# A change to a kernel

A Trainium2 kernel in raw Bass. Each change is traced through the code before it is run; then its result is given, and at the end why.

## The inputs

From the reference program:

~~~python
kernel_name = 'mk_gnn_preln_d2_gnn_r32_90ce99'
~~~

The reference program's inputs, by name, type and shape:

~~~text
x: float32 [3125, 128]
src: int32 [53125]
dst: int32 [53125]
edge_attr_64: float32 [53125, 64]
edge_weight: float32 [53125]
L0_gnn_W_lin: float32 [128, 128]
L0_gnn_b_lin: float32 [128]
L0_gnn_W_edge: float32 [64, 128]
L0_gnn_b_edge: float32 [128]
L1_gnn_W1: float32 [128, 128]
L1_gnn_b1: float32 [128]
L1_gnn_W2: float32 [128, 128]
L1_gnn_b2: float32 [128]
~~~

## The kernel

This version passes the check below. Parts that the changes do not touch are left out, as marked.

~~~python
from contextlib import ExitStack
import concourse.bass as bass
from concourse import mybir
F32 = mybir.dt.float32
BF16 = mybir.dt.bfloat16
I32 = mybir.dt.int32
ALU = mybir.AluOpType
ACT = mybir.ActivationFunctionType
P = 128
BANK = 512
def build_graph_layers(nc, x, src, dst, edge_attr, edge_weight, W_lin, b_lin, W_edge, b_edge,
                       W1, b1, W2, b2, out):
    N, D = x.shape
    E, DE = edge_attr.shape
    T = -(-N // P)
    NP = T * P
    NR = N - (T - 1) * P
    C = -(-E // P)
    ER = E - (C - 1) * P
    K = 4
    PL = C // K
    LROW = K * P
    LR = E - (PL - 1) * LROW
    DX = DE + 2
    NB = -(-NP // BANK)
    EPS = 1e-5
    assert C % K == 0 and PL <= P and D == P and DX <= P
    TC = T + 1
# ... lines 29 to 37 left out
    wmat = nc.dram_tensor("wmat", [NP, NP], F32, kind="Internal").ap()
    with ExitStack() as ctx:
        def sb(name, shape, dt=F32):
            return ctx.enter_context(nc.sbuf_tensor(name, shape, dt))
        def sem(name):
            return ctx.enter_context(nc.semaphore(name))
        def psum(name, shape, dt=F32):
            return ctx.enter_context(nc.psum_tensor(name, shape, dt))
        x_sb = sb("x_sb", [P, T, D])
        z_sb = sb("z_sb", [P, T, D])
        sumT = sb("sumT", [P, NP])
        edge_buf = sb("edge_buf", [P, 2 * T * DX])
        edgeT = edge_buf[:, 0:NP]
# ... lines 51 to 53 left out
        wslot = arena[:, :].rearrange("p (k n) -> p k n", k=4)
# ... lines 55 to 63 left out
        edge_acc = sb("edge_acc", [P, T, DX])
# ... lines 65 to 68 left out
        hslot = sb("hslot", [P, 4, D])
# ... lines 70 to 84 left out
        parts = [scratch[:, q * (NP // 2):(q + 1) * (NP // 2)].bitcast(BF16) for q in range(2)]
# ... lines 86 to 89 left out
        before = sb("before", [P, C])
# ... lines 91 to 99 left out
        erow = sb("erow", [P, 2, DX])
        gath = sb("gath", [P, 2, D])
        msg = sb("msg", [P, 2, D])
        wl = sb("wl", [P, D])
        we = sb("we", [P, D])
        be = sb("be", [P, D])
        w1 = sb("w1", [P, D])
        w2 = sb("w2", [P, D])
        b1s = sb("b1s", [P, D])
        b2s = sb("b2s", [P, D])
        stats = sb("stats", [P, T, 6])
        mv = sb("mv", [P, T, 2])
        std = sb("std", [P, T])
        rstd = sb("rstd", [P, T])
# ... lines 114 to 119 stand in the diff
        x_in = sem("x_in")
        lists_in = sem("lists_in")
        weights_in = sem("weights_in")
        pads_set = sem("pads_set")
# ... lines 124 to 126 left out
        bias_sum = sem("bias_sum")
# ... lines 128 to 145 left out
        ln_std = sem("ln_std")
        z_ready = sem("z_ready")
# ... lines 148 to 164 left out
        edge_added = sem("edge_added")
        row_ready = sem("row_ready")
        parts_ready = sem("parts_ready")
        h_ready = sem("h_ready")
        row_summed = sem("row_summed")
        last_added = sem("last_added")
        last_taken = sem("last_taken")
        w_out = [sem(f"w_out{k}") for k in range(2)]
        w_stored = sem("w_stored")
        edge_t = sem("edge_t")
        w_in = [sem(f"w_in{k}") for k in range(4)]
        w_used = sem("w_used")
        sum_done = sem("sum_done")
# ... lines 178 to 183 stand in the diff
        out_done = sem("out_done")
        dve_chain = sem("dve_chain")
        pool_turn = sem("pool_turn")
        HALF = C // 2
        ZT = T // 2 + 1
        FIRST = 1
        ZL = T - 1 - FIRST * NSTG
        WEIGHED = range(2, TC, 3)
        BY_ACT = TC - len(WEIGHED)
        STORES = 4
        PIECES = [3, 5, 7, 9, 11, 13, 15, 17, 19, 21, 23, 24]
        PIECE = 6 * BANK // len(PIECES)
        def upper_half(ap):
# ... lines 197 to 202 stand in the diff
        def build_tiles(eng, body):
            for par in range(2):
                body(0, par)
            with eng.Fori(1, T // 2) as tt:
                for par in range(2):
                    body(tt, par)
            body(T // 2, 0)
        @block.sync
        def _(sp):
# ... lines 212 to 221 left out
            sp.dma_start(x_sb[:, 0:T - 1, :], x[0:(T - 1) * P, :].rearrange("(t p) f -> p t f", p=P)).then_inc(x_in, 16)
            sp.wait_ge(pads_set, 6)
            sp.dma_start(x_sb[0:NR, T - 1, :], x[(T - 1) * P:N, :]).then_inc(x_in, 16)
# ... lines 225 to 229 left out
            sp.dma_start(wl[:, :], W_lin).then_inc(weights_in, 16)
            sp.dma_start(w1[:, :], W1).then_inc(weights_in, 16)
            sp.dma_start(w2[:, :], W2).then_inc(weights_in, 16)
            sp.dma_start(we[0:DE, :], W_edge).then_inc(weights_in, 16)
            sp.dma_start(we[DE:DE + 1, :], b_lin.rearrange("(a d) -> a d", a=1)).then_inc(weights_in, 16)
            sp.dma_start(be[DE:DE + 1, :], b_edge.rearrange("(a d) -> a d", a=1)).then_inc(weights_in, 16)
            sp.dma_start(b1s[:, :], b1.rearrange("(a d) -> a d", a=1).broadcast_to([P, D])).then_inc(weights_in, 16)
            sp.dma_start(b2s[:, :], b2.rearrange("(a d) -> a d", a=1).broadcast_to([P, D])).then_inc(weights_in, 16)
            fast = sorted_fits(sp)
            with sp.If(fast):
                def stage_load(unit, k, last=False):
                    row = unit * (UNIT * P) + k * (STG * P)
                    if last:
# ... lines 243 to 245 left out
                        sp.dma_start(stage[0:ER, k, STG - 1, 0:DE], edge_attr[(C - 1) * P:E, :]).then_inc(stage_in[k], 16)
                    else:
                        sp.dma_start(stage[:, k, :, 0:DE],
                                     edge_attr[bass.ds(row, STG * P), :].rearrange("(c p) f -> p c f", p=P)).then_inc(stage_in[k], 16)
                    sp.dma_start(stage[:, k, :, DE:REC],
                                 metaX[:, bass.ds(unit * UNIT + k * STG, STG), :]).then_inc(stage_in[k], 16)
# ... lines 252 to 270 left out
                def load_records(t, par):
                    sp.wait_ge(diag_taken, t + 1)
                    at = records[bass.ds(t * (P * TC), P * TC), :].rearrange("(p j) r -> p j r", p=P)
# ... lines 274 to 276 left out
                with sp.Fori(0, (T - 3) // 2) as tt:
# ... lines 278 to 281 left out
                for k in range(NSTG):
                    sp.wait_ge(scattered[k], (UNITS - 1) * 16 * STG)
                    stage_load(UNITS - 1, k, last=(k == NSTG - 1))
                load_records(T - 3, (T - 3) % 2)
                for k in range(NSTG):
                    sp.wait_ge(scattered[k], UNITS * 16 * STG)
                for t in (T - 2, T - 1):
                    load_records(t, t % 2)
# ... lines 290 to 303 stand in the diff
                sp.wait_ge(gen_consts, 2)
                with sp.Fori(0, HALF - 1) as i:
                    for k in range(2):
                        sp.wait_ge(chunk_done, 2 * i + k + 1)
                        sp.dma_start(erow[:, k, 0:DE], edge_attr[bass.ds(i * (2 * P) + k * P, P), :]).then_inc(erow_in[k], 16)
                sp.wait_ge(chunk_done, C - 1)
                sp.dma_start(erow[:, 0, 0:DE], edge_attr[(C - 2) * P:(C - 1) * P, :]).then_inc(erow_in[0], 16)
                sp.wait_ge(chunk_done, C)
                sp.dma_start(erow[0:ER, 1, 0:DE], edge_attr[(C - 1) * P:E, :]).then_inc(erow_in[1], 16)
# ... lines 313 to 325 stand in the diff
            pool.memset(listI[:, 1, :], N - 1).then_inc(pads_set, 1)
            pool.memset(listF[:, 2, :], 0.0).then_inc(pads_set, 1)
            pool.iota(iotaF[:, :], [[1, P]], base=0, channel_multiplier=0,
                      allow_small_or_imprecise_dtypes=True).then_inc(pool_consts, 1)
# ... lines 330 to 332 left out
            pool.memset(x_sb[:, T - 1, :], 0.0).then_inc(pads_set, 1)
            pool.memset(we[:, :], 0.0).then_inc(pads_set, 1)
# ... lines 335 to 337 left out
            pool.memset(edge_acc[:, :, :], 0.0).then_inc(pool_consts, 1)
            fast = sorted_fits(pool)
            with pool.If(fast):
# ... lines 341 to 345 left out
                def scatter_units(first, end):
                    with pool.Fori(first, end) as n:
                        for k in range(NSTG):
                            pool.wait_ge(stage_in[k], n * 32 + 32)
                            pool.sem_inc(pool_turn, 1)
# ... lines 351 to 362 left out
            with pool.Else():
                pool.iota(iota_n, [[1, NP]], base=0, channel_multiplier=0,
                          allow_small_or_imprecise_dtypes=True).then_inc(gen_consts, 1)
                pool.memset(erow[:, :, :], 1.0).then_inc(gen_consts, 1)
                for r in range(3):
                    pool.wait_ge(table_out, 16 * (r + 1))
                    with pool.Fori(0, HALF) as i:
                        for k in range(2):
                            pool.wait_ge(idx_ready, 2 * i + k + 1 + r * C)
                            pool.wait_ge(msg_ready, 2 * i + k + 1 + r * C)
                            pool.sem_inc(pool_turn, 1)
                            pool.indirect_dma_start(
                                out=gath[:, k, :], out_offset=None, in_=table[:, :],
                                in_offset=bass.IndirectOffsetOnAxis(ap=slotI[:, k, :], axis=0)).then_inc(gath_in[k], 16)
        @block.scalar
# ... lines 378 to 386 stand in the diff
                def weigh(tt, u):
                    s, j = u % 4, u % TC
                    if j in WEIGHED:
                        return
                    act.wait_ge(ohd_ready, tt * (2 * TC) + u + 1)
                    act.activation(ohw[:, s, :], ohs[:, s, :], ACT.Copy,
                                   scale=rec[:, (u // TC) % 2, j, DE + 1:DE + 2]).then_inc(ohw_ready, 1)
                AHEAD = 2
                def take_last(t):
                    act.wait_ge(last_added, t)
                    act.activation(last_row[:, :], work[0][:, 3 * P:4 * P], ACT.Copy).then_inc(last_taken, 1)
                def store_row(tt, par, q):
                    if q == 0:
                        act.wait_ge(row_ready, tt * 2 + (par + 1))
                    cols = slice(q * NP // STORES, (q + 1) * NP // STORES)
                    act.dma_start(wmat[bass.ds(tt * (2 * P) + par * P, P), cols], rows[:, par, 1, cols]).then_inc(w_out[par], 16)
                def tile(tt, par):
                    t = tt * 2 + par
                    first = isinstance(tt, int) and tt == 0 and par == 0
                    before_ = (tt, 0) if par else (tt - 1, 1)
                    for j in range(TC):
# ... lines 408 to 410 left out
                        if j == 0:
                            act.wait_ge(row_summed, t + 1)
                            act.wait_ge(edge_added, t + 1)
                        if j % 4 == 2 and j // 4 < STORES and not first:
                            store_row(*before_, j // 4)
                        if j == TC - 1:
                            if not first:
                                act.wait_ge(w_out[1 - par], before_[0] * (16 * STORES) + 16 * STORES)
                            continue
                        act.wait_ge(built, tt * (2 * TC) + (u + 5))
                        if j == 4 and not first:
                            take_last(tt * 2 + par)
                        act.activation(rows[:, par, :, j * P:(j + 1) * P],
                                       work[j % 2][:, 0:2 * P].rearrange("p (m n) -> p m n", m=2), ACT.Copy)
                        act.activation(edge_row[:, par, j, :], work[j % 2][:, 2 * P:2 * P + DX], ACT.Copy).then_inc(evac, 1)
                for u in range(AHEAD):
                    weigh(0, u)
                build_tiles(act, tile)
                for q in range(STORES):
# ... lines 430 to 468 stand in the diff
            pe.wait_ge(pool_consts, 6)
            pe.wait_ge(lists_f, 2)
            for f in range(3):
                for k in range(K):
                    mm = pe.transpose(acc[:, f * BANK + k * PL:f * BANK + (k + 1) * PL],
                                      listF[0:PL, f, k * P:(k + 1) * P], ident[0:PL, 0:PL])
            mm.then_inc(lists_t, 1)
            pe.wait_ge(oh_src_ready, 1)
            tot = acc[0:T, 7 * BANK:7 * BANK + C]
            for j in range(T):
                mm = pe.matmul(tot, pick[:, T - 1 - j:2 * T - 1 - j], oh_src[:, j, :], start=(j == 0), stop=(j == T - 1))
            mm.then_inc(tot_done, 1)
            G = 5
            pairs = acc[0:G * T, 5 * BANK:5 * BANK + G * T].rearrange("p (c j) -> p c j", c=G)
            src_by_chunk = oh_src.rearrange("p j c -> p c j")
            def count_pairs(lo, hi):
                for q in range(lo, hi):
# ... lines 486 to 498 left out
            mm = pe.matmul(pairs[0:T, 0, :], oh_dst[:, (C - 1) * T:C * T], src_by_chunk[:, C - 1, :],
                           start=False, stop=True, skip_group_check=True)
            mm.then_inc(pairs_done, 1)
            pe.wait_ge(pairs_copied, 1)
            for g in range(G):
                mm = pe.matmul(acc[0:T, 4 * BANK:4 * BANK + T], ident[0:G * T, g * T:(g + 1) * T],
                               cnt[0:G * T, g * T:(g + 1) * T], start=(g == 0), stop=(g == G - 1))
            mm.then_inc(count_done, 1)
# ... lines 507 to 510 left out
            pe.matmul(acc[0:1, 6 * BANK + 64:6 * BANK + 65], bad[:, 2:3], ones_col[:, :], start=True, stop=True).then_inc(bad_done, 1)
            def clear_sums(n, bs):
                for lo, hi in bs:
                    pe.matmul(acc[0:n, lo:hi], zeros[:, 0:n], zeros[:, 0:hi - lo], start=True, stop=False,
                              skip_group_check=True)
            def chunk_sums(r):
                n = DX if r == 0 else P
                clear_sums(n, banks)
                with pe.Fori(0, HALF) as i:
                    for k in range(2):
                        if r == 0:
                            pe.wait_ge(erow_in[k], i * 16 + 16)
                            pe.wait_ge(ew_ready, 2 * i + k + 1)
                            lhs = erow[:, k, :]
                        else:
                            pe.wait_ge(msg_ready, 2 * i + k + 1 + (r - 1) * C + 2)
                            lhs = msg[:, k, :]
                        pe.wait_ge(oh_ready, 2 * i + k + 1 + r * C)
                        for lo, hi in banks:
                            mm = pe.matmul(acc[0:n, lo:hi], lhs, onehot[:, k, lo:hi], start=False, stop=False,
                                           skip_group_check=True)
                        mm.then_inc(chunk_done, 1)
                if r >= 2:
                    for t in range(T):
                        mm = pe.matmul(acc[:, t * P:(t + 1) * P], z_sb[:, t, :], ident[:, :], start=False,
                                       stop=False, skip_group_check=True)
                else:
# ... lines 538 to 543 stand in the diff
                pe.sem_inc(row_summed, 2)
                clear_sums(P, banks[:6])
                pe.wait_ge(parts_ready, 1)
                def sum_piece(t, par, lo, hi, out):
                    for q in range(3):
                        mm = pe.matmul(out, parts[q][:, bass.ds(t * P, P)], upper_half(rows[:, par, 0, lo:hi]),
                                       start=(q == 0 and lo == 6 * BANK), stop=(q == 2 and lo == 6 * BANK),
                                       skip_group_check=True)
                    return mm
                def sum_row(t, par, n):
                    if n == 0:
                        pe.wait_ge(row_ready, t + 1)
                    lo = n * PIECE
                    return sum_piece(t, par, lo, lo + PIECE, acc[:, lo:lo + PIECE])
                def sum_row_last(t, par):
                    return sum_piece(t, par, 6 * BANK, NP, work[0][:, 3 * P:4 * P])
                def chunk(tt, par, j):
# ... lines 561 to 575 left out
                    pe.matmul(b[:, 0:P], upper_half(ohd[:, s, :]), upper_half(ohs[:, s, :]), start=True, stop=True,
                              skip_group_check=True)
                    pe.matmul(b[:, P:2 * P], ohd[:, s, :], ohw[:, s, :], start=True, stop=(j < TC - 1),
                              skip_group_check=True)
                    if j == TC - 1:
                        pe.matmul(b[:, P:2 * P], identB[:, :], identB[:, :], start=False, stop=True, skip_group_check=True)
                    pe.matmul(b[:, 2 * P:2 * P + DX], ohs[:, s, :], rec[:, par, j, 0:DX], start=True, stop=True,
                              skip_group_check=True).then_inc(built, 1)
                def tile(tt, par):
                    for j in range(TC):
                        chunk(tt, par, j)
                        if j in PIECES and not (isinstance(tt, int) and tt == 0 and par == 0):
                            mm = sum_row(tt * 2 + (par - 1), 1 - par, PIECES.index(j))
                            if j == PIECES[-1]:
                                mm.then_inc(row_summed, 1)
                build_tiles(pe, tile)
                for n in range(len(PIECES)):
                    sum_row(T - 1, 0, n)
# ... lines 594 to 654 stand in the diff
            def link(ins):
                chain[0] += 1
                ins.then_inc(dve_chain, 1)
# ... lines 658 to 675 stand in the diff
            dve.tensor_scalar(triB[:, :], iotaF[:, :], pcol[:, :], None, ALU.is_gt)
            dve.tensor_scalar(pick[:, :], iotaF[:, 0:2 * T - 1], float(T - 1), None, ALU.is_equal)
            dve.tensor_scalar(spread[:, :, :], iotaF[0:T, 0:T].unsqueeze(2).broadcast_to([T, T, P]), pcol[0:T, :], None,
                              ALU.is_equal)
            dve.tensor_scalar(upto[:, :], iotaF[0:T, 0:T], pcol[0:T, :], None, ALU.is_ge)
            dve.tensor_scalar(sel[:, :], pcol[:, :], float(DE + 1), None, ALU.is_equal)
            dve.tensor_scalar(iotaD[:, :], iotaF[:, :], 1.0, None, ALU.add).then_inc(consts, 1)
# ... lines 683 to 686 left out
            for f in range(3):
                last = dve.tensor_copy(metaP[:, f, :].rearrange("p (l k) -> p l k", k=K),
                                       acc[:, f * BANK:f * BANK + K * PL].rearrange("p (k l) -> p l k", k=K))
            link(last)
            S_HI, D_HI, WR, POS, S_LO, D_LO = range(6)
            for f in range(2):
                last = dve.tensor_copy(ti[:, f, :], metaP[:, f, :])
# ... lines 694 to 701 left out
            for j in range(T):
                last = dve.tensor_scalar(oh_src[:, j, :], shiB[:, :], float(j), None, ALU.is_equal)
            last.then_inc(oh_src_ready, 1)
            for t in range(T):
                last = dve.tensor_scalar(oh_dst.rearrange("p (c t) -> p c t", t=T)[:, :, t], dhiB[:, :], float(t), None, ALU.is_equal)
            last.then_inc(oh_dst_ready, 1)
            earlier = [before[:, :], tf[:, S_LO, :]]
            for e in earlier:
                last = dve.memset(e, 0.0)
# ... lines 711 to 721 left out
            for j in range(T):
# ... lines 723 to 725 left out
                last = dve.copy_predicated(earlier[j % 2], oh_src[:, j, :].bitcast(mybir.dt.uint16),
                                           acc[:, (j % 4) * BANK:(j % 4) * BANK + C])
                last.then_inc(rank_taken, 1)
# ... lines 729 to 751 left out
            G = 5
            dve.wait_ge(pairs_done, 1)
            dve.tensor_copy(cnt[0:G * T, :], acc[0:G * T, 5 * BANK:5 * BANK + G * T]).then_inc(pairs_copied, 1)
# ... lines 755 to 759 left out
            dve.tensor_reduce(rowsum[:, :], acc[0:T, 4 * BANK:4 * BANK + T], mybir.AxisListType.X, ALU.add).then_inc(rowsum_ready, 1)
            link(dve.scalar_tensor_tensor(out=cnt[0:T, 0:T], in0=ident[0:T, 0:T], scalar=-float(P),
                                          in1=acc[0:T, 4 * BANK:4 * BANK + T], op0=ALU.mult, op1=ALU.add))
            link(dve.tensor_reduce(bad[0:T, 1:2], cnt[0:T, 0:T], mybir.AxisListType.X, ALU.max))
            link(dve.tensor_scalar(bad[0:T, 1:2], bad[0:T, 1:2], -float(P), 0.0, ALU.add, ALU.max))
            link(dve.tensor_tensor(bad[:, 2:3], bad[:, 0:1], bad[:, 1:2], ALU.add))
            dve.wait_ge(cum_done, 1)
            link(dve.memset(unitI[:, :], FIRST))
            link(dve.tensor_scalar(unitF[:, :], acc[0:1, 6 * BANK:6 * BANK + T], float(UNIT * P - 1),
                                   float(FIRST * UNIT * P), ALU.add, ALU.max))
# ... lines 770 to 772 left out
            link(dve.tensor_scalar(unitI[:, T + 1:T + 2], unitI[:, ZT:ZT + 1], 1, 0, ALU.subtract, ALU.max))
            dve.tensor_scalar(unitF[:, 0:1], unitI[:, T - 3:T - 2], float(UNITS - 2), None, ALU.is_gt)
            link(dve.tensor_scalar(unitF[:, 1:2], unitI[:, T - 2:T - 1], float(UNITS - 1), None, ALU.is_gt))
            for k in range(2):
                link(dve.tensor_tensor(bad[0:1, 2:3], bad[0:1, 2:3], unitF[:, k:k + 1], ALU.add))
            dve.tensor_tensor(bad[:, 2:3], bad[:, 2:3], bad[:, 3:4], ALU.add).then_inc(bad_ready, 1)
# ... lines 779 to 785 stand in the diff
            def take_slots(n, i, k):
                dve.tensor_copy(slotF[:, k, :], metaP[:, :, bass.ds(2 * i + k, 1)].rearrange("p f a -> p (f a)")).then_inc(ew_ready, 1)
            def one_hot(k):
                dve.tensor_scalar(onehot[:, k, :], iota_n, slotF[:, k, 0:1], None, ALU.is_equal).then_inc(oh_ready, 1)
            def weigh_rows(r):
                with dve.Fori(0, HALF) as i:
                    for k in range(2):
                        n = 2 * i + k + 1
                        dve.wait_ge(chunk_done, n + (r + 1) * C)
                        take_slots(n, i, k)
                        dve.tensor_copy(slotI[:, k, :], metaP[:, 1, bass.ds(2 * i + k, 1)]).then_inc(idx_ready, 1)
                        dve.wait_ge(ew_ready, n + (r + 1) * C)
                        one_hot(k)
                        dve.wait_ge(gath_in[k], i * 16 + 16 + r * HALF * 16)
                        dve.tensor_scalar(msg[:, k, :], gath[:, k, :], ones_col[:, :] if r == 0 else slotF[:, k, 2:3],
                                          None, ALU.mult).then_inc(msg_ready, 1)
            fast = sorted_fits(dve)
            with dve.If(fast):
                dve.memset(sumT[:, 6 * BANK:NP], 0.0)
                dve.wait_ge(z_ready, 1)
                rowsF = z_sb[:, :, :].rearrange("p t f -> p (t f)")
                for q in range(2):
                    link(dve.tensor_copy(parts[q], rowsF))
                    link(dve.tensor_tensor(rowsF, rowsF, parts[q], ALU.subtract))
                dve.tensor_copy(parts[2], rowsF).then_inc(parts_ready, 1)
                dve.sem_inc(diag_taken, 2)
                dve.sem_inc(edge_added, 2)
                dve.sem_inc(last_added, 1)
                def one_hots(tt, u):
                    par, j, s = (u // TC) % 2, u % TC, u % 4
# ... lines 816 to 819 left out
                    dve.tensor_scalar(ohd[:, s, :], iotaD[:, :], r[:, DE + 3:DE + 4], None, ALU.is_equal)
                    ins = dve.tensor_scalar(ohs[:, s, :], iotaF[:, :], r[:, DE + 2:DE + 3], None, ALU.is_equal)
                    if j in WEIGHED:
                        ins = dve.tensor_scalar(ohw[:, s, :], iotaF[:, :], r[:, DE + 2:DE + 3], r[:, DE + 1:DE + 2],
                                                ALU.is_equal, ALU.mult)
                    ins.then_inc(ohd_ready, 1)
                AHEAD = 3
                def tile(tt, par):
                    t = tt * 2 + par
                    for j in range(TC):
                        u = par * TC + j
                        first = isinstance(tt, int) and tt == 0 and par == 0
# ... lines 832 to 842 left out
                    dve.tensor_tensor(dst_, dst_, b[:, 0:2 * P].rearrange("p (m n) -> p m n", m=2),
                                      ALU.add).then_inc(row_ready, 1)
                    at = edge_acc[:, bass.ds(t, 1), :].rearrange("p a f -> p (a f)")
                    dve.wait_ge(edge_added, t + 2)
                    dve.tensor_tensor(at, at, b[:, 2 * P:2 * P + DX], ALU.add).then_inc(diag_taken, 1)
                def add_edges(t, par, second):
                    part = slice(T // 2, T) if second else slice(0, T // 2)
                    if not second:
                        dve.wait_ge(diag_taken, t + 3)
                    ins = dve.tensor_tensor(edge_acc[:, part, :], edge_acc[:, part, :], edge_row[:, par, part, :], ALU.add)
                    if second:
                        ins.then_inc(edge_added, 1)
                def add_last(t):
                    dve.wait_ge(last_taken, t + 1)
                    dve.tensor_tensor(sumT[:, 6 * BANK:NP], sumT[:, 6 * BANK:NP], last_row[:, :],
                                      ALU.add).then_inc(last_added, 1)
                for u in range(AHEAD):
                    one_hots(0, u)
# ... lines 861 to 866 stand in the diff
                dve.wait_ge(gen_consts, 2)
                with dve.Fori(0, HALF) as i:
                    for k in range(2):
                        dve.wait_ge(chunk_done, 2 * i + k + 1)
                        take_slots(0, i, k)
                        dve.tensor_copy(erow[:, k, DE + 1:DX], metaP[:, 2, bass.ds(2 * i + k, 1)])
                        dve.wait_ge(ew_ready, 2 * i + k + 1)
# ... lines 874 to 907 stand in the diff
    import numpy as _np
    import concourse.bacc as _bacc
    from concourse import mybir as _mybir
# ... lines 911 to 921 left out
~~~

## The check

Each version is built for the chip and then run in the instruction-level simulator with its race detector on. The run must end, and the outputs must be finite and agree with the reference within bounds. A version can fail by a data race, a semaphore race, a deadlock, NaN or inf, wrong values, a read of memory that it has not written, or a refusal by the build. The simulator fills memory that was never written with NaN and refuses most reads of bytes that still belong to an earlier tile.

## Change 1, to the kernel above

~~~diff
--- before.py
+++ after.py
@@ -114,6 +114,7 @@
         deg = sb("deg", [P, T])
         degpos = sb("degpos", [P, T])
         dinv = sb("dinv", [P, T])
+        coef = sb("coef", [P, 2, T])
         sel = sb("sel", [P, 1])
         acc = psum("acc", [P, 8 * BANK])
         work = [acc[:, (6 + q) * BANK:(7 + q) * BANK] for q in range(2)]
@@ -178,6 +179,10 @@
         sum_copied = sem("sum_copied")
         deg_done = sem("deg_done")
         proj_done = sem("proj_done")
+        proj_read = sem("proj_read")
+        stats_taken = sem("stats_taken")
+        coef_ready = sem("coef_ready")
+        z_bank = sem("z_bank")
         deg_safe = sem("deg_safe")
         deg_sqrt = sem("deg_sqrt")
         out_ready = sem("out_ready")
@@ -197,6 +202,17 @@
             return ap.bitcast(BF16).rearrange("p (n h) -> p n h", h=2)[:, :, 1]
         banks = [(b * BANK, min(NP, (b + 1) * BANK)) for b in range(NB)]
         block = ctx.enter_context(nc.Block())
+        def group(g):
+            return range(4 * g, min(T, 4 * g + 4))
+        def weight_tiles(eng, body):
+            body(0, 0)
+            with eng.Fori(0, (T - 5) // 4) as q:
+                for c in range(1, 5):
+                    body(q, c)
+            for c in range((T - 5) // 4 * 4 + 1, T):
+                body(0, c)
+        def slot_of(r, c):
+            return (c + r * T) % 4
         def sorted_fits(eng):
             eng.wait_ge(flag_ready, 1)
             return eng.value_load(flagI[0:1, 0:1], min_val=0, max_val=1)
@@ -290,14 +306,11 @@
                 sp.wait_ge(w_stored, 1)
                 sp.wait_ge(sum_done, 1)
                 for r in range(2):
-                    if r:
-                        sp.wait_ge(w_used, T + 4)
-                    with sp.Fori(0, T // 4) as q:
-                        for k in range(4):
-                            sp.wait_ge(w_used, q * 4 + (k + 1 + r * T))
-                            sp.dma_start(wslot[:, k, :], wmat[bass.ds(q * (4 * P) + k * P, P), :]).then_inc(w_in[k], 16)
-                    sp.wait_ge(w_used, (r + 1) * T)
-                    sp.dma_start(wslot[:, 0, :], wmat[(T - 1) * P:T * P, :]).then_inc(w_in[0], 16)
+                    def load_weights(q, c):
+                        k = slot_of(r, c)
+                        sp.wait_ge(w_used, q * 4 + (c + 1 + r * T))
+                        sp.dma_start(wslot[:, k, :], wmat[bass.ds(q * (4 * P) + c * P, P), :]).then_inc(w_in[k], 16)
+                    weight_tiles(sp, load_weights)
             with sp.Else():
                 for z, n in zip(zeros_out, (ZT, ZL - ZT)):
                     sp.wait_ge(z, 16 * n)
@@ -313,13 +326,17 @@
                 for r in range(3):
                     sp.wait_ge(z_ready, r + 1)
                     if r:
-                        sp.wait_ge(sum_done, r + 1)
+                        sp.wait_ge(sum_done, (r + 1) * NB)
                     sp.dma_start(table.rearrange("(t p) f -> p t f", p=P), z_sb[:, :, :]).then_inc(table_out, 16)
                     sp.wait_ge(table_out, 16 * (r + 1))
-            sp.wait_ge(out_ready, 1)
-            sp.dma_start(out[0:(T - 1) * P, :].rearrange("(t p) f -> p t f", p=P), z_sb[:, 0:T - 1, :]).then_inc(out_done, 16)
-            sp.dma_start(out[(T - 1) * P:N, :], z_sb[0:NR, T - 1, :]).then_inc(out_done, 16)
-            sp.wait_ge(out_done, 32)
+            for g in range(NB):
+                sp.wait_ge(out_ready, g + 1)
+                lo, hi = group(g)[0], group(g)[-1] + 1
+                if hi == T:
+                    sp.dma_start(out[(T - 1) * P:N, :], z_sb[0:NR, T - 1, :]).then_inc(out_done, 16)
+                else:
+                    sp.dma_start(out[lo * P:hi * P, :].rearrange("(t p) f -> p t f", p=P), z_sb[:, lo:hi, :]).then_inc(out_done, 16)
+            sp.wait_ge(out_done, 16 * NB)
         @block.gpsimd
         def _(pool):
             pool.memset(listI[:, 0, :], -1).then_inc(pads_set, 1)
@@ -378,9 +395,9 @@
         def _(act):
             act.wait_ge(ln_var, 1)
             act.activation(std[:, :], std[:, :], ACT.Sqrt).then_inc(ln_std, 1)
-            def copy_sums(done, dstT, n):
-                act.wait_ge(sum_done, done)
-                for lo, hi in banks:
+            def copy_sums(r, dstT, n):
+                for b, (lo, hi) in enumerate(banks):
+                    act.wait_ge(sum_done, r * NB + b + 1)
                     act.activation(dstT[0:n, lo:hi], acc[0:n, lo:hi], ACT.Copy).then_inc(sum_copied, 1)
             fast = sorted_fits(act)
             with act.If(fast):
@@ -430,39 +447,41 @@
                     store_row(T // 2, 0, q)
                 act.wait_ge(row_summed, T + 2)
                 take_last(T)
-                copy_g0 = 6
                 act.wait_ge(sum_done, 1)
-                for lo, hi in banks[:copy_g0]:
-                    act.activation(sumT[:, lo:hi], acc[:, lo:hi], ACT.Copy).then_inc(sum_copied, 1)
-                act.wait_ge(w_out[0], 16 * STORES * (T // 2 + 1))
-                act.sem_inc(w_stored, 1)
-                for g in range(-(-T // 4)):
-                    n = min(4, T - 4 * g)
+                for g, (lo, hi) in enumerate(banks):
+                    if g < NB - 1:
+                        act.activation(sumT[:, lo:hi], acc[:, lo:hi], ACT.Copy).then_inc(sum_copied, 1)
                     act.wait_ge(edge_t, g + 1)
-                    act.activation(edgeT[0:DX, g * BANK:g * BANK + n * P], work[g % 2][0:DX, 0:n * P],
-                                   ACT.Copy).then_inc(sum_copied, 1)
-                act.sem_inc(sum_copied, 2 * NB - copy_g0 - -(-T // 4))
+                    act.activation(edgeT[0:DX, lo:hi], work[g % 2][0:DX, 0:hi - lo], ACT.Copy).then_inc(sum_copied, 1)
+                    if g == 1:
+                        act.wait_ge(w_out[0], 16 * STORES * (T // 2 + 1))
+                        act.sem_inc(w_stored, 1)
+                act.sem_inc(sum_copied, 1)
             with act.Else():
-                copy_sums(1, edgeT, DX)
-                copy_sums(2, sumT, P)
+                copy_sums(0, edgeT, DX)
+                copy_sums(1, sumT, P)
             act.wait_ge(deg_safe, 1)
             act.activation(degpos[:, :], deg[:, :], ACT.Sqrt).then_inc(deg_sqrt, 1)
             act.wait_ge(ln_var, 2)
             act.activation(std[:, :], std[:, :], ACT.Sqrt).then_inc(ln_std, 1)
             for r in range(2):
                 with act.If(fast):
-                    act.wait_ge(z_ready, r + 2)
-                    if r:
-                        act.wait_ge(w_used, T + 4)
-                    def copy_z(t, k, n):
-                        act.wait_ge(w_used, n)
-                        act.activation(hslot[:, k, :], z_sb[:, bass.ds(t, 1), :].rearrange("p a f -> p (a f)"),
-                                       ACT.Copy).then_inc(h_ready, 1)
-                    with act.Fori(0, T // 4) as q:
-                        for k in range(4):
-                            copy_z(q * 4 + k, k, q * 4 + (k + 1 + r * T))
-                    copy_z(T - 1, 0, (r + 1) * T)
-                copy_sums(3 + r, sumT, P)
+                    def scale_rows(q, c):
+                        k, t = slot_of(r, c), q * 4 + c
+                        act.wait_ge(w_used, t + (1 + r * T))
+                        if r == 0:
+                            act.activation(hslot[:, k, :], row_of(x_sb, t), ACT.Relu, bias=coef[:, 1, bass.ds(t, 1)],
+                                           scale=coef[:, 0, bass.ds(t, 1)]).then_inc(h_ready, 1)
+                        else:
+                            act.wait_ge(z_bank, q + (c // 4 + 1))
+                            act.activation(hslot[:, k, :], row_of(z_sb, t), ACT.Relu,
+                                           scale=dinv[:, bass.ds(t, 1)]).then_inc(h_ready, 1)
+                    def row_of(a, t):
+                        return a[:, bass.ds(t, 1), :].rearrange("p a f -> p (a f)")
+                    if r == 0:
+                        act.wait_ge(coef_ready, 1)
+                    weight_tiles(act, scale_rows)
+                copy_sums(2 + r, sumT, P)
         @block.tensor
         def _(pe):
             pe.wait_ge(consts, 1)
@@ -538,6 +557,15 @@
                     mm = pe.matmul(acc[0:n, NP - P:NP], zeros[:, 0:n], zeros[:, 0:P], start=False, stop=False,
                                    skip_group_check=True)
                 mm.then_inc(sum_done, 1)
+                pe.wait_ge(sum_done, r * NB + 1)
+                pe.sem_inc(sum_done, NB - 1)
+            def project(r, g):
+                for t in group(g):
+                    cols = slice(t * P, (t + 1) * P)
+                    mm = pe.matmul(acc[:, cols], sumT[:, cols], (wl, w1, w2)[r][:, :], start=True, stop=(r > 0))
+                    if r == 0:
+                        mm = pe.matmul(acc[:, cols], edgeT[0:DX, cols], we[0:DX, :], start=False, stop=True)
+                mm.then_inc(proj_done, 1)
             fast = sorted_fits(pe)
             with pe.If(fast):
                 pe.sem_inc(built, 4)
@@ -594,61 +622,65 @@
                 pe.wait_ge(evac, T * T)
                 sum_row_last(T - 1, 0).then_inc(row_summed, 1)
                 pe.wait_ge(row_summed, T + 2)
-                pe.sem_inc(sum_done, 1)
-                pe.wait_ge(edge_added, T + 2)
-                for g in range(-(-T // 4)):
-                    if g == 0:
-                        pe.wait_ge(last_added, T + 1)
+                pe.sem_inc(sum_done, 2 * NB)
+                pe.sem_inc(w_used, 4)
+                pe.wait_ge(weights_in, 16 * 8)
+                pe.wait_ge(bias_sum, 1)
+                def turn_edges(g):
                     if g >= 2:
-                        pe.wait_ge(sum_copied, 6 + g - 1)
-                    for t in range(4 * g, min(T, 4 * g + 4)):
+                        pe.wait_ge(sum_copied, 2 * g - 2)
+                    for t in group(g):
                         mm = pe.transpose(work[g % 2][0:DX, (t % 4) * P:(t % 4 + 1) * P], edge_acc[:, t, :], ident[:, :])
                     mm.then_inc(edge_t, 1)
-                pe.wait_ge(edge_t, -(-T // 4))
-                pe.sem_inc(sum_done, 1)
+                pe.wait_ge(edge_added, T + 2)
+                pe.wait_ge(last_added, T + 1)
+                turn_edges(0)
+                for g in range(NB):
+                    if g + 1 < NB:
+                        turn_edges(g + 1)
+                    pe.wait_ge(sum_copied, min(2 * g + 2, 2 * NB - 1))
+                    project(0, g)
             with pe.Else():
                 chunk_sums(0)
                 pe.wait_ge(sum_copied, NB)
                 chunk_sums(1)
-            pe.wait_ge(sum_copied, 2 * NB)
-            for t in range(T):
-                mm = pe.matmul(acc[:, 7 * BANK + t:7 * BANK + t + 1], edgeT[0:DX, t * P:(t + 1) * P], sel[0:DX, :],
-                               start=True, stop=True)
-            mm.then_inc(deg_done, 1)
-            pe.wait_ge(weights_in, 16 * 8)
-            pe.wait_ge(bias_sum, 1)
-            for r in range(3):
-                if r:
+                pe.wait_ge(sum_copied, 2 * NB)
+                for t in range(T):
+                    mm = pe.matmul(acc[:, 7 * BANK + t:7 * BANK + t + 1], edgeT[0:DX, t * P:(t + 1) * P], sel[0:DX, :],
+                                   start=True, stop=True)
+                mm.then_inc(deg_done, 1)
+                pe.wait_ge(weights_in, 16 * 8)
+                pe.wait_ge(bias_sum, 1)
+                for g in range(NB):
+                    project(0, g)
+            for r in range(1, 3):
+                with pe.If(fast):
+                    def weigh_tile(q, c):
+                        k, t = slot_of(r - 1, c), q * 4 + c
+                        before_ = (r - 1) * len(range(k, T, 4))
+                        pe.wait_ge(w_in[k], q * 16 + 16 * (c // 4 + 1 + before_))
+                        pe.wait_ge(h_ready, t + (1 + (r - 1) * T))
+                        for b, (lo, hi) in enumerate(banks):
+                            first = isinstance(q, int) and t == 0
+                            if first:
+                                pe.wait_ge(proj_read, (r - 1) * NB + b + 1)
+                            mm = pe.matmul(acc[:, lo:hi], hslot[:, k, :], wslot[:, k, lo:hi], start=first,
+                                           stop=False, skip_group_check=True)
+                            if isinstance(q, int) and t == T - 1:
+                                mm.then_inc(sum_done, 1)
+                        if not (isinstance(q, int) and t == T - 1):
+                            mm.then_inc(w_used, 1)
+                        else:
+                            pe.wait_ge(sum_done, (r + 2) * NB)
+                            pe.sem_inc(w_used, 1)
+                    weight_tiles(pe, weigh_tile)
+                with pe.Else():
+                    pe.wait_ge(proj_read, r * NB)
                     pe.wait_ge(z_ready, r + 1)
-                    with pe.If(fast):
-                        if r == 1:
-                            pe.sem_inc(w_used, 4)
-                        clear_sums(P, banks)
-                        def w_tile(k, w_at, h_at):
-                            pe.wait_ge(w_in[k], w_at)
-                            pe.wait_ge(h_ready, h_at)
-                            for lo, hi in banks:
-                                mm = pe.matmul(acc[:, lo:hi], hslot[:, k, :], wslot[:, k, lo:hi], start=False,
-                                               stop=False, skip_group_check=True)
-                            return mm
-                        with pe.Fori(0, T // 4) as q:
-                            for k in range(4):
-                                w_tile(k, q * 16 + (16 + (r - 1) * 16 * (T // 4 + (k == 0))),
-                                       q * 4 + (k + 1 + (r - 1) * T)).then_inc(w_used, 1)
-                        mm = w_tile(0, 16 * r * (T // 4 + 1), r * T)
-                        mm.then_inc(w_used, 1)
-                        pe.wait_ge(w_used, r * T + 4)
-                        pe.sem_inc(sum_done, 1)
-                    with pe.Else():
-                        chunk_sums(r + 1)
-                    pe.wait_ge(sum_copied, (r + 2) * NB)
-                w = (wl, w1, w2)[r]
-                for t in range(T):
-                    cols = slice(t * P, (t + 1) * P)
-                    mm = pe.matmul(acc[:, cols], sumT[:, cols], w[:, :], start=True, stop=(r > 0))
-                    if r == 0:
-                        mm = pe.matmul(acc[:, cols], edgeT[0:DX, cols], we[0:DX, :], start=False, stop=True)
-                mm.then_inc(proj_done, 1)
+                    chunk_sums(r + 1)
+                for g in range(NB):
+                    pe.wait_ge(sum_copied, (r + 1) * NB + g + 1)
+                    project(r, g)
         @block.vector
         def _(dve):
             chain = [0]
@@ -658,18 +690,8 @@
                 dve.wait_ge(dve_chain, chain[0])
             def wide(col):
                 return col.unsqueeze(2).broadcast_to([P, T, D])
-            def layer_norm_relu(r):
-                for t in range(T):
-                    last = dve.bn_stats(stats[:, t, :], x_sb[:, t, :])
-                link(last)
-                for t in range(T):
-                    last = dve.bn_aggr(mv[:, t, :], stats[:, t, :])
-                link(last)
+            def variances():
                 dve.tensor_scalar(std[:, :], mv[:, :, 1], EPS, None, ALU.add).then_inc(ln_var, 1)
-                dve.wait_ge(ln_std, r + 1)
-                link(dve.reciprocal(rstd[:, :], std[:, :]))
-                link(dve.tensor_tensor(z_sb[:, :, :], x_sb[:, :, :], wide(mv[:, :, 0]), ALU.subtract))
-                link(dve.tensor_tensor(z_sb[:, :, :], z_sb[:, :, :], wide(rstd[:, :]), ALU.mult))
             dve.wait_ge(pool_consts, 2)
             dve.tensor_scalar(ident[:, :], iotaF[:, :], pcol[:, :], None, ALU.is_equal)
             dve.tensor_scalar(identB[:, :], iotaF[:, :], pcol[:, :], None, ALU.is_equal)
@@ -779,7 +801,17 @@
             dve.wait_ge(bad_done, 1)
             dve.tensor_scalar(flagI[:, :], acc[0:1, 6 * BANK + 64:6 * BANK + 65], 0.0, None, ALU.is_equal).then_inc(flag_ready, 1)
             dve.wait_ge(x_in, 32)
-            layer_norm_relu(0)
+            for t in range(T):
+                last = dve.bn_stats(stats[:, t, :], x_sb[:, t, :])
+            link(last)
+            for t in range(T):
+                last = dve.bn_aggr(mv[:, t, :], stats[:, t, :])
+            link(last)
+            variances()
+            dve.wait_ge(ln_std, 1)
+            link(dve.reciprocal(rstd[:, :], std[:, :]))
+            link(dve.tensor_tensor(z_sb[:, :, :], x_sb[:, :, :], wide(mv[:, :, 0]), ALU.subtract))
+            link(dve.tensor_tensor(z_sb[:, :, :], z_sb[:, :, :], wide(rstd[:, :]), ALU.mult))
             dve.tensor_scalar(z_sb[:, :, :], z_sb[:, :, :], 0.0, None, ALU.max).then_inc(z_ready, 1)
             dve.wait_ge(weights_in, 16 * 8)
             dve.tensor_tensor(we[DE:DE + 1, :], we[DE:DE + 1, :], be[DE:DE + 1, :], ALU.add).then_inc(bias_sum, 1)
@@ -861,6 +893,8 @@
                 build_tiles(dve, tile)
                 for second in range(2):
                     add_edges(T - 1, 0, second)
+                dve.wait_ge(edge_added, T + 2)
+                link(dve.tensor_scalar(deg[:, :], edge_acc[:, :, DE + 1], 1.0, None, ALU.add))
                 add_last(T - 1)
             with dve.Else():
                 dve.sem_inc(chunk_done, 2)
@@ -874,34 +908,66 @@
                         one_hot(k)
                 dve.sem_inc(msg_ready, 2)
                 weigh_rows(0)
-            dve.wait_ge(deg_done, 1)
-            link(dve.tensor_scalar(deg[:, :], acc[:, 7 * BANK:7 * BANK + T], 1.0, None, ALU.add))
+                dve.wait_ge(deg_done, 1)
+                link(dve.tensor_scalar(deg[:, :], acc[:, 7 * BANK:7 * BANK + T], 1.0, None, ALU.add))
             link(dve.tensor_scalar(dinv[:, :], deg[:, :], 0.0, None, ALU.is_gt))
             dve.tensor_scalar(deg[:, :], deg[:, :], 1e-30, None, ALU.max).then_inc(deg_safe, 1)
+            def proj(g):
+                lo, hi = banks[g]
+                return acc[:, lo:hi].rearrange("p (t f) -> p t f", f=D)
+            def of(a, g):
+                return a[:, group(g)[0]:group(g)[-1] + 1, :]
+            for g in range(NB + 1):
+                if g < NB:
+                    dve.wait_ge(proj_done, g + 1)
+                    dve.scalar_tensor_tensor(out=of(x_sb, g), in0=proj(g), scalar=0.0, in1=of(x_sb, g),
+                                             op0=ALU.max, op1=ALU.add).then_inc(proj_read, 1)
+                if g:
+                    dve.wait_ge(proj_read, g)
+                    for t in group(g - 1):
+                        last = dve.bn_stats(stats[:, t, :], x_sb[:, t, :])
+                    last.then_inc(stats_taken, 1)
+                if g > 1:
+                    dve.wait_ge(stats_taken, g - 1)
+                    for t in group(g - 2):
+                        dve.bn_aggr(mv[:, t, :], stats[:, t, :])
+            dve.wait_ge(stats_taken, NB)
+            for t in group(NB - 1):
+                last = dve.bn_aggr(mv[:, t, :], stats[:, t, :])
+            link(last)
+            variances()
             dve.wait_ge(deg_sqrt, 1)
             link(dve.reciprocal(degpos[:, :], degpos[:, :]))
             link(dve.tensor_tensor(dinv[:, :], dinv[:, :], degpos[:, :], ALU.mult))
-            for r in range(3):
-                if r:
-                    with dve.If(1 - fast):
-                        weigh_rows(r)
-                dve.wait_ge(proj_done, r + 1)
-                proj = acc[:, 0:NP].rearrange("p (t f) -> p t f", f=D)
-                if r == 0:
-                    link(dve.scalar_tensor_tensor(out=x_sb[:, :, :], in0=proj, scalar=0.0, in1=x_sb[:, :, :],
-                                                  op0=ALU.max, op1=ALU.add))
-                    layer_norm_relu(1)
-                    link(dve.tensor_scalar(z_sb[:, :, :], z_sb[:, :, :], 0.0, None, ALU.max))
-                    dve.tensor_tensor(z_sb[:, :, :], z_sb[:, :, :], wide(dinv[:, :]), ALU.mult).then_inc(z_ready, 1)
-                    continue
-                bias = (b1s, b2s)[r - 1][:, :].unsqueeze(1).broadcast_to([P, T, D])
-                link(dve.tensor_tensor(z_sb[:, :, :], proj, wide(dinv[:, :]), ALU.mult))
-                link(dve.tensor_tensor(z_sb[:, :, :], z_sb[:, :, :], bias, ALU.add))
-                if r == 1:
-                    link(dve.tensor_scalar(z_sb[:, :, :], z_sb[:, :, :], 0.0, None, ALU.max))
-                    dve.tensor_tensor(z_sb[:, :, :], z_sb[:, :, :], wide(dinv[:, :]), ALU.mult).then_inc(z_ready, 1)
-                else:
-                    dve.tensor_tensor(z_sb[:, :, :], z_sb[:, :, :], x_sb[:, :, :], ALU.add).then_inc(out_ready, 1)
+            dve.wait_ge(ln_std, 2)
+            link(dve.reciprocal(rstd[:, :], std[:, :]))
+            link(dve.tensor_tensor(coef[:, 0, :], rstd[:, :], dinv[:, :], ALU.mult))
+            dve.scalar_tensor_tensor(out=coef[:, 1, :], in0=mv[:, :, 0], scalar=-1.0, in1=coef[:, 0, :],
+                                     op0=ALU.mult, op1=ALU.mult).then_inc(coef_ready, 1)
+            with dve.If(1 - fast):
+                dve.wait_ge(coef_ready, 1)
+                link(dve.tensor_tensor(z_sb[:, :, :], x_sb[:, :, :], wide(coef[:, 0, :]), ALU.mult))
+                link(dve.tensor_tensor(z_sb[:, :, :], z_sb[:, :, :], wide(coef[:, 1, :]), ALU.add))
+                dve.tensor_scalar(z_sb[:, :, :], z_sb[:, :, :], 0.0, None, ALU.max).then_inc(z_ready, 1)
+                weigh_rows(1)
+            bias = (b1s[:, :].unsqueeze(1).broadcast_to([P, T, D]), b2s[:, :].unsqueeze(1).broadcast_to([P, T, D]))
+            def scale_back(r, g):
+                dve.wait_ge(proj_done, r * NB + g + 1)
+                dve.tensor_tensor(of(z_sb, g), proj(g), dinv[:, group(g)[0]:group(g)[-1] + 1].unsqueeze(2)
+                                  .broadcast_to([P, len(group(g)), D]), ALU.mult).then_inc(proj_read, 1)
+                dve.wait_ge(proj_read, r * NB + g + 1)
+            for g in range(NB):
+                scale_back(1, g)
+                dve.tensor_tensor(of(z_sb, g), of(z_sb, g), of(bias[0], g), ALU.add).then_inc(z_bank, 1)
+            with dve.If(1 - fast):
+                dve.wait_ge(z_bank, NB)
+                link(dve.tensor_scalar(z_sb[:, :, :], z_sb[:, :, :], 0.0, None, ALU.max))
+                dve.tensor_tensor(z_sb[:, :, :], z_sb[:, :, :], wide(dinv[:, :]), ALU.mult).then_inc(z_ready, 1)
+                weigh_rows(2)
+            link(dve.tensor_tensor(x_sb[:, :, :], x_sb[:, :, :], bias[1], ALU.add))
+            for g in range(NB):
+                scale_back(2, g)
+                dve.tensor_tensor(of(z_sb, g), of(z_sb, g), of(x_sb, g), ALU.add).then_inc(out_ready, 1)
 _INS = ['x', 'src', 'dst', 'edge_attr_64', 'edge_weight', 'L0_gnn_W_lin', 'L0_gnn_b_lin', 'L0_gnn_W_edge',
         'L0_gnn_b_edge', 'L1_gnn_W1', 'L1_gnn_b1', 'L1_gnn_W2', 'L1_gnn_b2']
 def kernel(**inputs):
~~~

### Trace

1. Hunks in order.
- `coef` added, 2·T fp32 per partition.
- Semaphores `proj_read`, `stats_taken`, `coef_ready`, `z_bank` added.
- `group`, `weight_tiles`, `slot_of` added.
- SP weight loads use `weight_tiles`, with `w_used`, `w_in`, `wslot`.
- The table wait becomes `(r + 1) * NB`; output DMAs go per group.
- ACT: `copy_sums` waits per bank; the fast tail interleaves `sumT` and `edgeT` copies and moves `w_stored`; `scale_rows` replaces `copy_z`.
- PE: `chunk_sums` raises `sum_done` by NB; `project` and `turn_edges` added; degree matmuls move into Else; `weigh_tile` added.
- DVE: `layer_norm_relu` unrolled; `deg` computed in both branches; per-group projection reads; `coef`; two `If(1 - fast)` blocks; `scale_back`.

2. Shapes. `PIECE = 6 * BANK // 12` = 256. `sum_row_last` writes `6 * BANK` to NP into 128 columns, so NP = 3200, T = 25, TC = 26, NB = 7. The last bank is 3072:3200, and `group(6)` is [24]. `weight_tiles`: t = 0; then q = 0..4 with c = 1..4, giving 1..20; then c = 21..24. All 25 tiles are covered once.

3. Do slots and counts of the weight loads agree? PE adds 4 to `w_used`. Load t of layer r waits for t + 1 + 25r. For t = 4, r = 0 that is 5, so tile 0 in slot 0 has been used. For t = 0, r = 1 the slot is 25 % 4 = 1 and the wait is 26, so 22 tiles are used, tile 21 of slot 1 included. PE waits on `w_in[k]`: middle trip q = 2, c = 3, r = 1 is slot 3, t = 11, value 32 + 16·1 = 48, the third load. In layer two, k = 0 has `before_` = 7 and the others 6, matching `range(k, 25, 4)`. Tile 24 of layer two is slot 1, value 16·(6 + 1 + 6) = 208, its thirteenth load. The counts agree.

4. Can the loads overwrite live `arena` bytes now that they start early? The layout of `arena` is left out. SP waits for `w_stored`, which ACT raises after `edge_t` 2 and `w_out[0]`. PE transposes only after `edge_added` T + 2 and `last_added` T + 1. Readers of `edge_row`, `rows` and `last_row` have therefore finished. Nothing printed shows an overlap.

5. `sum_done` in the fast branch: 14 after `sem_inc(sum_done, 2 * NB)`; the last tile of layer one adds seven, reaching 21, equal to `(r + 2) * NB` for r = 1; layer two reaches 28. `copy_sums(2, ...)` waits for 15..21. PE matmuls complete in order, so each bank's value is meaningful.

6. Bank reuse in the fast tail. `turn_edges(g)` waits for `2 * g - 2`: at g = 2 that is 2, both copies of group 0 done. At g = 6 it is 10, covering group 4's `work[0]`. Project g waits for 2g + 2, so its bank has left for `sumT`. The final wait is `min(14, 13)` = 13.

7. Which increments can meet that 13? ACT makes 6 `sumT` copies and 7 `edgeT` copies, 13 in all, then `act.sem_inc(sum_copied, 1)` with no wait before it. The Trainium skill's PSUM page says that an increment executed by the sequencer may fire while the earlier engine instruction is still in flight. Twelve completed copies plus this increment also make 13. PE could then read `edgeT[0:DX, 3072:3200]` and write bank 6 while the thirteenth copy still works there. The old full wait of 14 needed all increments. This is a possible semaphore race.

8. DVE in the fast branch. `link` adds one to the Python value `chain[0]`, gives the instruction one increment of `dve_chain`, and waits for `chain[0]`. The Python body of both an If and its Else is traced, but only one runs. Do the branches keep the count right? In `with dve.If(fast)` there are four links in the `parts` loop and the new `link(dve.tensor_scalar(deg[:, :], edge_acc[:, :, DE + 1], ...))`: five. In `with dve.Else()` the change puts `dve.wait_ge(deg_done, 1)` and another `link(dve.tensor_scalar(deg[:, :], acc[:, 7 * BANK:...` there.

9. Numbers: let K be the links before the If. Inside fast the last wait is K + 5 and the semaphore is K + 5. Tracing Else raises `chain[0]` to K + 6, with its instruction skipped at run time. The next common line, `link(dve.tensor_scalar(dinv[:, :], deg[:, :], 0.0, ...))`, raises the semaphore to K + 6 and waits for K + 7. Nothing else increments `dve_chain` in the printed code; DVE sits behind this wait for ever.

10. Was that imbalance already harmless? Before, the printed Else held no link: `sem_inc(chunk_done, 2)`, the chunk loop, `sem_inc(msg_ready, 2)`, `weigh_rows(0)`. The `deg` link stood after both branches. With fast taken, the old count was exact. With Else taken it was four short at the first later link, so a passing run must have taken fast. The new version is one short on fast, and on Else it is five short (K + 7 wanted, K + 2 reached). Both branches hang.

11. Consequences: `deg_safe` is never raised, so ACT stops at `act.wait_ge(deg_safe, 1)`. PE finishes `project(0, 6)` and stops at `proj_read` 1. SP stops at `w_used` 5 or at the output wait. The two `If(1 - fast)` blocks contain three more links that are skipped on fast, which would hang later links as well.

12. Remaining places. `coef` is written before `coef_ready`, and relu(x·c0 + c1) equals the scaled norm since `dinv` is not negative. `z_bank` at t = 24 is 0 + 24 // 4 + 1 = 7, as DVE gives. `bn_stats` and `bn_aggr` waits run 1..7 correctly. ACT takes per-partition scale and bias legally.

13. Weighing: the `dve_chain` shortfall is met on every schedule and on both branches, and stops the run. The `sum_copied` increment is a genuine ordering hole that the detector may report earlier. The forecast is a hang at the `dinv` link.

Verdict before the run: it deadlocks (chance of passing: 3 in 100).

### Result

The version failed with a semaphore race.

~~~text
SemaphoreRace: Activation (I-1806) increments semaphore 172:sum_copied from 13 to 14 and is not ordered after PE (I-3496)'s wait for it >= 12, which can be met by Activation (I-1801) (incremented it to 11), Activation (I-1803) (incremented it to 12) and also by Activation (I-1801) (incremented it to 11) and this update: on hardware the wait may pass after either.
~~~

## Trying a fix

Step 7 found it: `act.sem_inc(sum_copied, 1)` lets the wait for 12 pass at 11 counted copies. The repair needs a wait for all 13 copies. Steps 8 to 11 name a second fault, the branch counts of `dve_chain`; a separate count repairs it.

~~~diff
--- before.py
+++ after.py
@@ -189,4 +189,5 @@
         out_done = sem("out_done")
         dve_chain = sem("dve_chain")
+        gen_chain = sem("gen_chain")
         pool_turn = sem("pool_turn")
         HALF = C // 2
@@ -457,4 +458,5 @@
                         act.wait_ge(w_out[0], 16 * STORES * (T // 2 + 1))
                         act.sem_inc(w_stored, 1)
+                act.wait_ge(sum_copied, 2 * NB - 1)
                 act.sem_inc(sum_copied, 1)
             with act.Else():
@@ -684,9 +686,10 @@
         @block.vector
         def _(dve):
-            chain = [0]
-            def link(ins):
-                chain[0] += 1
-                ins.then_inc(dve_chain, 1)
-                dve.wait_ge(dve_chain, chain[0])
+            chain = [0, 0]
+            def link(ins, g=0):
+                s = (dve_chain, gen_chain)[g]
+                chain[g] += 1
+                ins.then_inc(s, 1)
+                dve.wait_ge(s, chain[g])
             def wide(col):
                 return col.unsqueeze(2).broadcast_to([P, T, D])
@@ -898,4 +901,5 @@
                 add_last(T - 1)
             with dve.Else():
+                dve.sem_inc(dve_chain, 5)
                 dve.sem_inc(chunk_done, 2)
                 dve.wait_ge(gen_consts, 2)
@@ -910,5 +914,5 @@
                 weigh_rows(0)
                 dve.wait_ge(deg_done, 1)
-                link(dve.tensor_scalar(deg[:, :], acc[:, 7 * BANK:7 * BANK + T], 1.0, None, ALU.add))
+                link(dve.tensor_scalar(deg[:, :], acc[:, 7 * BANK:7 * BANK + T], 1.0, None, ALU.add), 1)
             link(dve.tensor_scalar(dinv[:, :], deg[:, :], 0.0, None, ALU.is_gt))
             dve.tensor_scalar(deg[:, :], deg[:, :], 1e-30, None, ALU.max).then_inc(deg_safe, 1)
@@ -947,6 +951,6 @@
             with dve.If(1 - fast):
                 dve.wait_ge(coef_ready, 1)
-                link(dve.tensor_tensor(z_sb[:, :, :], x_sb[:, :, :], wide(coef[:, 0, :]), ALU.mult))
-                link(dve.tensor_tensor(z_sb[:, :, :], z_sb[:, :, :], wide(coef[:, 1, :]), ALU.add))
+                link(dve.tensor_tensor(z_sb[:, :, :], x_sb[:, :, :], wide(coef[:, 0, :]), ALU.mult), 1)
+                link(dve.tensor_tensor(z_sb[:, :, :], z_sb[:, :, :], wide(coef[:, 1, :]), ALU.add), 1)
                 dve.tensor_scalar(z_sb[:, :, :], z_sb[:, :, :], 0.0, None, ALU.max).then_inc(z_ready, 1)
                 weigh_rows(1)
@@ -962,5 +966,5 @@
             with dve.If(1 - fast):
                 dve.wait_ge(z_bank, NB)
-                link(dve.tensor_scalar(z_sb[:, :, :], z_sb[:, :, :], 0.0, None, ALU.max))
+                link(dve.tensor_scalar(z_sb[:, :, :], z_sb[:, :, :], 0.0, None, ALU.max), 1)
                 dve.tensor_tensor(z_sb[:, :, :], z_sb[:, :, :], wide(dinv[:, :]), ALU.mult).then_inc(z_ready, 1)
                 weigh_rows(2)
~~~

The increment to 14 now follows all 13 copies, so it cannot stand in for one in the waits for 12 or 13. On fast, `dve_chain` meets every traced wait; Else adds the five links it skips and counts its own four in `gen_chain`. The patch costs one more semaphore. The early weight loads into the unprinted `arena` layout, and a link in a left-out line, are the remaining risks; the printed order makes both look small. Chance of passing: 77 in 100.

The patched version passed the check.

The run confirms that the patched version is clean in the check, though it was not run on a chip. The new ACT wait cures the race; it gives up only ACT's freedom to run ahead of its last copies. The `dve_chain` hunks were not tested alone, and no run showed the hang. The race message names instructions of the fast branch; no result shown exercises Else, and its added five is exact only if the left-out lines of the fast branch hold no link. Of the "four" links that the forecast gives to Else, one stands there; three stand in `with dve.If(1 - fast):` blocks.

## Why change 1 failed

An increment that a wait did not count is safe when it is ordered after the wait or after the increments that the wait counted. PE calls `turn_edges(6)` before the wait in question, so ACT's last `edge_t` wait does not supply the first order, and the bare increment lacks the second. The PSUM page gives the basis: a sequencer increment waits only for the dispatch of earlier engine instructions. A chip could therefore compute from stale `edgeT` data; no chip run shows it.

In the kernel before the change, PE's partial waits reached only 11 and stood before the last `edge_t` signal, and the final wait needed the full 14.

The trace in hindsight. Step 7 found the faulty increment but tied it only to the wait for 13, while the message names a partial wait one lower. Step 6 had closed these waits by count alone.

The decisive error is in step 13, which ranked the hang first because it is met on every schedule. Step 11 already placed ACT's stop at `act.wait_ge(deg_safe, 1)`, which follows the increment, and let PE pass all its projection waits of layer 0. DVE also issues `add_last(T - 1)` before the `dinv` link. Every participant in the race runs before the stall can end the run.

Step 11 also misplaces PE's stop: `pe.wait_ge(h_ready, ...)` precedes `proj_read`, and ACT never reaches `scale_rows`. On fast, SP stops at `w_used` 5 and does not reach the output wait.

The shortfall of one on fast in steps 8 to 10 recounts correctly from the printed lines, but the hang was not run. On Else, DVE would already stop inside the branch, at the `deg` link (K + 6 wanted, K + 1 reached), so step 10's K + 2 is never reached and step 13's `dinv` link is the stop on fast only. In the patched version the four links of the general path count on `gen_chain`, so skipping them no longer leaves `dve_chain` short, and Else starts by adding the five links of the fast branch.

To carry over. When one full wait is split into partial waits on a semaphore that also receives a bare `sem_inc`, test every partial threshold with that increment in place of the last engine completion. Before ranking a hang first, check whether the race's instructions all run before the stalled wait blocks them.
